# Expert loop fully unrolled, with token lists and row gathers moved two experts ahead and one token buffer per expert

A Trainium2 kernel in raw Bass, reviewed for correctness before it was run.

## The reference

~~~python
import numpy as np
import jax
import jax.numpy as jnp
def _softmax(x, axis=-1):
    return jax.nn.softmax(x, axis=axis)
def _gelu(x):
    return jax.nn.gelu(x, approximate=True)
def _silu(x):
    return jax.nn.silu(x)
def _sigmoid(x):
    return jax.nn.sigmoid(x)
def _layernorm(x, axis=-1, eps=1e-05):
    m = jnp.mean(x, axis=axis, keepdims=True)
    v = jnp.var(x, axis=axis, keepdims=True)
    return (x - m) / jnp.sqrt(v + eps)
def _scatter_add(tgt, idx, src, axis=0):
    return tgt.at[idx].add(src)
def _segment_sum(src, seg, n):
    return jax.ops.segment_sum(src, seg, n)
kernel_name = 'mk_lm_tower_d1_tok_ids1024_r4_df337a'
def setup_inputs(seed: int=0):
    np.random.seed(seed)
    _w = jnp.asarray
    def _rec_inputs():
        import jax
        import jax.numpy as jnp
        _rk = jax.random.key(seed)
        x = jax.random.randint(jax.random.fold_in(_rk, 1), (8, 512), 0, 7999, jnp.int32)
        return x
    x = _rec_inputs()
    def _L0_tok_setup():
        import jax, jax.numpy as jnp
        import numpy as np
        VOCAB = 8000
        EMBED = 256
        key = jax.random.key(seed)
        k_ids, k_w = jax.random.split(key)
        token_ids = jax.random.randint(k_ids, (4, 512), 0, VOCAB, dtype=jnp.int64 if jax.config.jax_enable_x64 else jnp.int32)
        weight = jax.random.truncated_normal(k_w, -3.0, 3.0, (VOCAB, EMBED), dtype=jnp.float32)
        return {'token_ids': token_ids, 'weight': weight}
    _L0_tok_all = _L0_tok_setup()
    _L0_tok_in = {k: v for k, v in _L0_tok_all.items() if k in ('weight',)}
    del _L0_tok_all
    def _L0_attn_setup():
        import jax, jax.numpy as jnp
        import numpy as np
        INF_APPROX = 1e+30
        ROTARY_BASE = 10000.0
        D_HEAD = 128
        def _rope(x, base=ROTARY_BASE):
            _, length, _, width = x.shape
            half = width // 2
            positions = jnp.arange(length, dtype=x.dtype)
            dims = jnp.arange(half, dtype=x.dtype)
            ang_freqs = jnp.power(base, -dims / half)
            radians = positions[:, None] * ang_freqs[None, :]
            cos = jnp.cos(radians)[None, :, None, :]
            sin = jnp.sin(radians)[None, :, None, :]
            even, odd = jnp.split(x, 2, axis=-1)
            return jnp.concatenate([even * cos - odd * sin, even * sin + odd * cos], axis=-1)
        key = jax.random.key(seed)
        k1, k2, k3, k4, k5 = jax.random.split(key, 5)
        B, T, M, H, D = (2, 1024, 256, 8, 128)
        n_layer = 24
        x = jax.random.normal(k1, (B, T, M), dtype=jnp.float32)
        std_qkv = M ** (-0.5)
        std_o = (M * 2 * n_layer) ** (-0.5)
        w_aq = jnp.zeros((M, H, D), dtype=jnp.float32)
        w_ak = std_qkv * jax.random.normal(k3, (M, H, D), dtype=jnp.float32)
        w_av = std_qkv * jax.random.normal(k4, (M, H, D), dtype=jnp.float32)
        w_ao = std_o * jax.random.normal(k5, (H, D, M), dtype=jnp.float32)
        return {'x': x, 'w_aq': w_aq, 'w_ak': w_ak, 'w_av': w_av, 'w_ao': w_ao}
    _L0_attn_all = _L0_attn_setup()
    _L0_attn_in = {k: v for k, v in _L0_attn_all.items() if k in ('w_aq', 'w_ak', 'w_av', 'w_ao')}
    del _L0_attn_all
    def _L0_ffn_setup():
        import jax, jax.numpy as jnp
        import numpy as np
        from math import ceil
        CAPACITY_FACTOR = 2.0
        MIN_CAPACITY = 4
        key = jax.random.key(seed)
        ks = jax.random.split(key, 4)
        B, S, D, Di, E = (4, 512, 256, 1024, 8)
        x = jax.random.normal(ks[0], (B, S, D), dtype=jnp.float32)
        Wr = jax.random.normal(ks[1], (D, E), dtype=jnp.float32) * D ** (-0.5)
        W1 = jax.random.normal(ks[2], (E, D, Di), dtype=jnp.float32) * D ** (-0.5)
        b1 = jnp.zeros((E, Di), dtype=jnp.float32)
        W2 = jax.random.normal(ks[3], (E, Di, D), dtype=jnp.float32) * Di ** (-0.5)
        b2 = jnp.zeros((E, D), dtype=jnp.float32)
        return {'x': x, 'Wr': Wr, 'W1': W1, 'b1': b1, 'W2': W2, 'b2': b2}
    _L0_ffn_all = _L0_ffn_setup()
    _L0_ffn_in = {k: v for k, v in _L0_ffn_all.items() if k in ('Wr', 'W1', 'b1', 'W2', 'b2')}
    del _L0_ffn_all
    return {'x': x, 'L0_tok_weight': _L0_tok_in['weight'], 'L0_attn_w_aq': _L0_attn_in['w_aq'], 'L0_attn_w_ak': _L0_attn_in['w_ak'], 'L0_attn_w_av': _L0_attn_in['w_av'], 'L0_attn_w_ao': _L0_attn_in['w_ao'], 'L0_ffn_Wr': _L0_ffn_in['Wr'], 'L0_ffn_W1': _L0_ffn_in['W1'], 'L0_ffn_b1': _L0_ffn_in['b1'], 'L0_ffn_W2': _L0_ffn_in['W2'], 'L0_ffn_b2': _L0_ffn_in['b2']}
def reference(x, L0_tok_weight, L0_attn_w_aq, L0_attn_w_ak, L0_attn_w_av, L0_attn_w_ao, L0_ffn_Wr, L0_ffn_W1, L0_ffn_b1, L0_ffn_W2, L0_ffn_b2):
    import jax
    import jax.numpy as jnp
    def _L0_tok_ref(token_ids, weight):
        import jax, jax.numpy as jnp
        import numpy as np
        VOCAB = 8000
        EMBED = 256
        return jnp.take(weight, token_ids, axis=0)
    def _L0_attn_ref(x, w_aq, w_ak, w_av, w_ao):
        import jax, jax.numpy as jnp
        import numpy as np
        INF_APPROX = 1e+30
        ROTARY_BASE = 10000.0
        D_HEAD = 128
        def _rope(x, base=ROTARY_BASE):
            _, length, _, width = x.shape
            half = width // 2
            positions = jnp.arange(length, dtype=x.dtype)
            dims = jnp.arange(half, dtype=x.dtype)
            ang_freqs = jnp.power(base, -dims / half)
            radians = positions[:, None] * ang_freqs[None, :]
            cos = jnp.cos(radians)[None, :, None, :]
            sin = jnp.sin(radians)[None, :, None, :]
            even, odd = jnp.split(x, 2, axis=-1)
            return jnp.concatenate([even * cos - odd * sin, even * sin + odd * cos], axis=-1)
        B, T, M = x.shape
        q = jnp.einsum('btm,mhd->bthd', x, w_aq)
        k = jnp.einsum('btm,mhd->bthd', x, w_ak)
        v = jnp.einsum('btm,mhd->bthd', x, w_av)
        q = _rope(q)
        k = _rope(k)
        s = jnp.einsum('bihd,bjhd->bhij', q, k) / D_HEAD
        i = jnp.arange(T)[:, None]
        j = jnp.arange(T)[None, :]
        mask = (i < j).astype(x.dtype)[None, None, :, :]
        s = s - jnp.asarray(INF_APPROX, x.dtype) * mask
        p = jax.nn.softmax(s, axis=-1)
        o = jnp.einsum('bhij,bjhd->bihd', p, v)
        r = jnp.einsum('bihd,hdm->bim', o, w_ao)
        return r
    def _L0_ffn_ref(x, Wr, W1, b1, W2, b2):
        import jax, jax.numpy as jnp
        import numpy as np
        from math import ceil
        CAPACITY_FACTOR = 2.0
        MIN_CAPACITY = 4
        B, S, D = x.shape
        E = Wr.shape[1]
        N = B * S
        k = max(MIN_CAPACITY, ceil(N * CAPACITY_FACTOR / E))
        xt = x.reshape(N, D)
        scores = jax.nn.softmax(xt @ Wr, axis=-1)
        G, idx = jax.lax.top_k(scores.T, k)
        X_in = xt[idx]
        h = jax.nn.gelu(jnp.einsum('ekd,edh->ekh', X_in, W1) + b1[:, None, :], approximate=False)
        X_e = jnp.einsum('ekh,ehd->ekd', h, W2) + b2[:, None, :]
        contrib = (G[..., None] * X_e).reshape(E * k, D)
        out = jnp.zeros((N, D), dtype=x.dtype).at[idx.reshape(-1)].add(contrib)
        return out.reshape(B, S, D)
    h = _L0_tok_ref(x, L0_tok_weight)
    h = h + _L0_attn_ref(_layernorm(h, axis=-1), L0_attn_w_aq, L0_attn_w_ak, L0_attn_w_av, L0_attn_w_ao)
    h = h + _L0_ffn_ref(_layernorm(h, axis=-1), L0_ffn_Wr, L0_ffn_W1, L0_ffn_b1, L0_ffn_W2, L0_ffn_b2)
    return h
_drawn_inputs = setup_inputs
def setup_inputs(seed=0):
    import zlib
    import numpy as np
    out = dict(_drawn_inputs(seed))
    spreads = {'L0_attn_w_aq': (0.0, 0.675), 'L0_ffn_b1': (0.0, 0.267), 'L0_ffn_b2': (0.0, 0.1)}
    factors = {'L0_attn_w_ak': 5.539}
    for name, (base, spread) in spreads.items():
        noise = np.random.default_rng([zlib.crc32(name.encode()), seed]).standard_normal(out[name].shape)
        drawn = base * np.exp(spread * noise) if base else spread * noise
        out[name] = jnp.asarray(drawn.astype(out[name].dtype))
    for name, factor in factors.items():
        out[name] = (out[name] * factor).astype(out[name].dtype)
    return out
~~~

## The kernel before

This version passed the check below.

Parts that the change does not touch are left out, as marked.

~~~python
import concourse.bass as bass
from concourse import mybir
from concourse.alu_op_type import AluOpType as ALU
from contextlib import ExitStack
F32 = mybir.dt.float32
F32R = mybir.dt.float32r
BF16 = mybir.dt.bfloat16
I32 = mybir.dt.int32
ACT = mybir.ActivationFunctionType
AX = mybir.AxisListType
P = 128
B, T, M = 8, 512, 256
H, D = 8, 128
VOCAB = 8000
N = B * T
TB = T // P
KT = M // P
NB = N // P
E, DI, TOPK = 8, 1024, 1024
EPS = 1e-5
ROWS = [(3, 0, 0, 0), (2, 1, 0, 512), (0, 1, 384, 896), (1, 0, 0, 1024)]
P_COL = {ib: col for ib, _, _, col in ROWS}
ROW_AT = {ib: k for k, (ib, _, _, _) in enumerate(ROWS)}
P_COLS = sum((ib + 1) * P for ib in range(TB))
PT_COL = {0: 0, 1: 512, 2: 896, 3: 1152}
T_FILLS = [([(2, 2), (2, 3), (3, 3)], 896), ([(0, 0), (0, 1), (0, 2), (0, 3)], 0),
           ([(1, 1), (1, 2), (1, 3)], 512)]
V_SLOT = {0: [0, 1], 1: [2], 2: [3], 3: [4], 4: [5], 5: [6], 6: [7], 7: []}
def build_attention(nc, a, ident, h2, x2, wr, shared):
    ctx = ExitStack()
    with ctx:
        def sb(name, shape, dt=F32):
            return ctx.enter_context(nc.sbuf_tensor(name, shape, dt))
        def sem(name):
            return ctx.enter_context(nc.semaphore(name))
# ... lines 36 to 65 left out
        bank = [ctx.enter_context(nc.psum_tensor(f"bank{i}", [P, 512], F32)) for i in range(8)]
# ... lines 67 to 75 left out
        block = ctx.enter_context(nc.Block())
        def after(eng, name, count):
            if isinstance(count, int) and count <= 0:
                return
            eng.wait_ge(s[name], count)
        def alone(eng):
            eng.sem_inc(s["apart"], 1)
        def batches(eng, body):
            body(0, range(8), lambda h: h >= 0)
            with eng.Fori(1, B - 1) as b:
# ... lines 86 to 94 left out
        def _(sp):
# ... lines 96 to 106 left out
            def store_h2(b):
                after(sp, "r_evac", b + 1)
                sp.dma_start(out_b[:, bass.ds(b * TB, TB), :], h2[:]).then_inc(s["h2_out"], 16)
            def store_x2(b):
                after(sp, "x2_ready", TB * (b + 1))
                sp.dma_start(rows_b[:, bass.ds(b * TB, TB), 0:M], x2[:, bass.ds(b * TB, TB), :])\
                    .then_inc(s["x2_out"], 16)
            def body(b, slots, ok):
                if not (isinstance(b, int) and b == 0):
                    store_h2(b - 1)
# ... lines 117 to 126 left out
        def _(pool):
            nc.gpsimd.memset(neg_half[:], -0.5).then_inc(s["consts"], 1)
            def gather(b, blocks):
                after(pool, "ids_in", (b + 1) * 16)
                after(pool, "res_in", b * 16)
# ... lines 132 to 173 left out
            rsqrt(0)
            def body(b, slots, ok):
                for h in slots:
                    n = b * H + h
# ... lines 178 to 200 left out
        def _(act):
# ... lines 202 to 246 left out
            hi_of(w_o[0][:], wraw_o, "w_hi")
            def body(b, slots, ok):
                for h in slots:
                    n = b * H + h
# ... lines 251 to 280 left out
        def _(dve):
# ... lines 282 to 360 left out
            def layernorm2(b, h, half):
                if isinstance(b, int) and b == 0 or h >= H:
                    return
                if h == 3:
# ... lines 365 to 376 left out
            low_of(w_qkv["v"][1][:], wraw["v"], w_qkv["v"][0][:], "w_lo")
            def body(b, slots, ok):
                for h in slots:
                    n = b * H + h
# ... lines 381 to 386 left out
                    if live:
                        rope(b, h, "k")
                    if isinstance(b, int) and b == 0 and h == 0:
                        after(dve, "w_hi", 7)
                        low_of(w_o[1][:], wraw_o, w_o[0][:], "w_lo")
# ... lines 392 to 425 left out
                    if h == 2 and ok(h - 3):
                        evacuate(b - 1)
                    if h == 3 and not (isinstance(b, int) and b == 0):
                        aggregate2(b - 1)
                    if h == 10:
                        evacuate(b)
                    if len(slots) == H and h == 6:
                        normalise(b + 1)
            batches(dve, body)
        @block.tensor
        def _(pe):
            PARTS = [(0, 0), (0, 1), (1, 0)]
            def products(out, pairs, start=True, stop=True):
                todo = [(l[i], r[j]) for l, r in pairs for i, j in PARTS]
                for c, (l, r) in enumerate(todo):
# ... lines 441 to 443 left out
            def xt(b):
                after(pe, "xn_ready", b + 1)
                for kt in range(KT):
                    after(pe, "k_rope" if kt else "q_rope", b * H)
                    for tb in range(TB):
                        last = nc.tensor.transpose(proj_ps[kt][:, tb * P:(tb + 1) * P],
                                                   xn[:, tb, kt * P:(kt + 1) * P], ident[:])
                    last.then_inc(s["xt_tr"], 1)
            def project(b, h, x):
                n = b * H + h
                ps = proj_ps[0 if x == "q" else 1]
                if h == 0:
                    after(pe, "xt_lo", KT * (b + 1))
                elif x == "q":
                    after(pe, "v_lo", 2 * TB * b + V_SLOT[h - 1][-1] + 1)
                elif h == 1:
                    after(pe, "v_lo", 2 * TB * b + 2)
                else:
                    after(pe, "k_rope", n)
                products(ps[:], [([w[:, kt, h * D:(h + 1) * D] for w in w_qkv[x]],
                                  [t[:, kt, :] for t in xT]) for kt in range(KT)])\
                    .then_inc(s[f"{x}_proj"], 1)
            def values(b, h, i):
                n = b * H + h
                g, jb = divmod(V_SLOT[h][i], TB)
                after(pe, "k_rope" if i else "q_rope", n + 1)
                products(proj_ps[i][:], [([t[:, kt, jb * P:(jb + 1) * P] for t in xT],
                                          [w[:, kt, g * 512:(g + 1) * 512] for w in w_qkv["v"]])
                                         for kt in range(KT)]).then_inc(s["v_proj"], 1)
            def scores(b, h, ks):
                n = b * H + h
                for k in ks:
# ... lines 476 to 480 left out
                    last = nc.tensor.matmul(s_ps[bk][:, pc + ib * P:pc + w], ident_bf[:], mask_bf[:],
                                            start=False, stop=True)
                last.then_inc(s["s_done"], 1)
            def turn(b, h, f):
                n = b * H + h
                after(pe, "o_lo" if f == 1 else "t_lo", n if f == 1 else 3 * n + f // 2)
                for c, (jb, ib) in enumerate(T_FILLS[f][0]):
                    col = P_COL[ib] + jb * P
# ... lines 489 to 491 left out
            def weigh(b, h):
# ... lines 493 to 495 left out
                after(pe, "v_lo", 2 * TB * b + TB * (g + 1) if 0 <= h < H
                      else 2 * TB * (b - 1) + TB * (g + 1))
                order = [0, 2, 3, 1]
                for jb in order:
# ... lines 500 to 508 left out
            def output(b, h, half):
                n = b * H + h
                hh = h % H
                after(pe, "o_lo", n + 1)
                if isinstance(b, int) and b == 0 and h == 0:
                    pe.wait_ge(s["w_lo"], 4)
                if hh == 0:
                    after(pe, "r_evac", b if h >= 0 else b - 1)
                for ib in (2 * half, 2 * half + 1):
                    last = products(r_ps[half][:, (ib % 2) * M:(ib % 2 + 1) * M],
# ... lines 519 to 525 left out
            xt(0)
            def body(b, slots, ok):
                for h in slots:
                    n = b * H + h
                    live = ok(h) and h < H
                    if live:
                        if isinstance(b, int) and b == 0 and h == 0:
                            pe.wait_ge(s["w_lo"], 1)
                        project(b, h, "q")
                        if isinstance(b, int) and b == 0 and h == 0:
                            pe.wait_ge(s["w_lo"], 2)
                        project(b, h, "k")
# ... lines 538 to 549 left out
                    if live:
                        if isinstance(b, int) and b == 0 and h == 0:
                            pe.wait_ge(s["w_lo"], 3)
                        for i in range(len(V_SLOT[h])):
# ... lines 554 to 566 left out
                    if ok(h - 2):
                        turn(b, h - 2, 2)
            batches(pe, body)
LIST_A = 32
CH = TOPK // P
HALF = 512
DT = DI // P
ROW = M + E
def build_router(nc, a, ident, h2, x2, wr, score, score_rows, shared):
    ctx = ExitStack()
    with ctx:
        def sb(name, shape, dt=F32):
            return ctx.enter_context(nc.sbuf_tensor(name, shape, dt))
        NG = NB // TB
# ... lines 581 to 587 left out
        x_ps = [[ctx.enter_context(nc.psum_tensor(f"rx{i}{kt}", [P, TB * P], F32))
                 for kt in range(KT)] for i in range(2)]
        lT_ps = [ctx.enter_context(nc.psum_tensor(f"r_lT_ps{i}", [E, TB * P], F32))
                 for i in range(2)]
        l_ps = ctx.enter_context(nc.psum_tensor("r_logits", [P, NB, E], F32))
        names = "r_tr r_copy0 r_copy1 r_logitsT r_lT r_logits_done r_step r_exp r_score r_const r_aggr r_eps r_rstd".split()
        s = {n: ctx.enter_context(nc.semaphore(n)) for n in names} | shared
# ... lines 595 to 606 left out
        def _(pool):
            nc.gpsimd.memset(neg_half[:], -0.5).then_inc(s["r_const"], 1)
            pool.wait_ge(s["r_const"], 1)
            pool.wait_ge(s["r_aggr"], 1)
            nc.gpsimd.tensor_scalar(rstd[:], mean_var[:, :, 1], EPS, None, ALU.add)\
                .then_inc(s["r_eps"], 1)
            pool.wait_ge(s["r_eps"], 1)
# ... lines 614 to 705 left out
def build_experts(nc, a, ident, score, shared):
    ctx = ExitStack()
    with ctx:
        def sb(name, shape, dt=F32):
            return ctx.enter_context(nc.sbuf_tensor(name, shape, dt))
        def ps(name, shape=(P, 512)):
            return ctx.enter_context(nc.psum_tensor(name, list(shape), F32))
        groups_f, groups = sb("groups_f", [P, 2, P]), sb("groups", [P, 2, P], BF16)
        EH = 2
        scoreT = sb("scoreT", [P, EH, P])
        least = sb("least", [P, EH], I32)
        step_bits = sb("step_bits", [P, 3, EH], I32)
        step_f = sb("step_f", [P, EH])
        cand = sb("cand", [P, 3, EH], I32)
        hits = sb("hits", [P, 3, EH, P], BF16)
        count_bf = sb("count_bf", [P, 3, EH], BF16)
        enough = sb("enough", [P, 3, EH])
        steps = sb("steps", [P, EH])
        steps_i = sb("steps_i", [P, EH], I32)
        above, equal = sb("above", [P, EH, P]), sb("equal", [P, EH, P])
        chosen = sb("chosen", [P, EH, P])
# ... lines 727 to 729 left out
        all_ones = sb("all_ones", [P, P])
        place = sb("place", [P, E, NB], I32)
        place_a, place_b = sb("place_a", [P, E, NB], I32), sb("place_b", [P, E, NB], I32)
        at_a, at_b = sb("at_a", [P, E, NB], BF16), sb("at_b", [P, E, NB], BF16)
        iota_i = sb("iota_i", [P, LIST_A], I32)
        iota32 = sb("iota32", [P, LIST_A], BF16)
        blk_i = sb("blk_i", [P, NB], I32)
        blk_no = sb("blk_no", [P, NB], BF16)
        tok_i = sb("tok_i", [P, 1], I32)
        tok_no = sb("tok_no", [P, 1])
        hot_a = sb("hot_a", [P, NB, LIST_A], BF16)
        hot_b = sb("hot_b", [P, NB, 3, LIST_A], BF16)
        list_tok = sb("list_tok", [LIST_A, LIST_A])
        list_f = sb("list_f", [LIST_A, LIST_A])
        tokens = [sb(f"tokens{i}", [P, CH], I32) for i in range(2)]
        raw1, raw2 = sb("raw1", [P, KT, DI]), sb("raw2", [P, DT, M])
        w1 = [[sb(f"w1_{i}{p}", [P, KT, DI], F32R) for p in ("hi", "lo")] for i in range(2)]
        w2 = [[sb(f"w2_{i}{p}", [P, DT, M], F32R) for p in ("hi", "lo")] for i in range(2)]
        b1_rows = sb("b1_rows", [E * DT, P])
        b1 = sb("b1", [P, E * DT])
        b1_e = [sb(f"b1_e{i}", [P, DT]) for i in range(2)]
        b2 = sb("b2", [P, E, M])
        got = [sb(f"got{i}", [P, CH, ROW]) for i in range(2)]
        gate = [sb(f"gate{i}", [P, CH]) for i in range(2)]
        xT = [[sb(f"e_xT{i}{p}", [P, KT, TOPK], F32R) for p in ("hi", "lo")] for i in range(2)]
        hid = sb("hid", [P, 2, HALF])
        hT = [sb(f"hT_{p}", [P, 4, HALF], F32R) for p in ("hi", "lo")]
# ... lines 757 to 763 left out
        s = {n: ctx.enter_context(nc.semaphore(n)) for n in names} | shared
        block = ctx.enter_context(nc.Block())
        def after(eng, name, count):
            if isinstance(count, int) and count <= 0:
                return
            eng.wait_ge(s[name], count)
        def alone(eng):
            eng.sem_inc(s["e_apart"], 1)
        STEPS = 2 * DT
        RING = 4
        ITERATIONS = 15
        LAG = 2
        def experts(eng, body):
            for i in range(2):
                body(i, i, True)
            with eng.Fori(1, E // 2 - 1) as j:
                for i in range(2):
                    body(j * 2 + i, i, True)
            for i in range(2):
                body(E - 2 + i, i, i == 0)
        def wide(x):
            return x.unsqueeze(2).to_broadcast([P, E, NB])
        @block.sync
        def _(sp):
            sp.dma_start(groups_f[:], a["groups"][:, :, :]).then_inc(s["c_in"], 16)
            sp.dma_start(b1_rows[:], a["b1"].rearrange("e (t p) -> (e t) p", p=P))\
                .then_inc(s["c_in"], 16)
            sp.dma_start(b2[:], a["b2"].rearrange("(o e) m -> o e m", o=1).to_broadcast([P, E, M]))\
                .then_inc(s["b2_in"], 16)
            def load(e):
                after(sp, "w_lo2", 2 * e)
                sp.dma_start(raw1[:], a["w1"][e].rearrange("(t p) n -> p t n", p=P))\
                    .then_inc(s["raw_in"], 16)
                sp.dma_start(raw2[:], a["w2"][e].rearrange("(t p) m -> p t m", p=P))\
                    .then_inc(s["raw_in"], 16)
            load(0)
            experts(sp, lambda e, i, more: load(e + 1) if more else None)
            for half in range(2):
                sp.wait_ge(s[f"added{half}"], 16 * TB * E)
        @block.gpsimd
        def _(pool):
            nc.gpsimd.iota(iota_i[:], [[1, LIST_A]], base=0, channel_multiplier=0)\
                .then_inc(s["c_const"], 1)
            nc.gpsimd.iota(blk_i[:], [[1, NB]], base=0, channel_multiplier=0)\
                .then_inc(s["c_const"], 1)
            nc.gpsimd.iota(tok_i[:], [[1, 1]], base=0, channel_multiplier=1)\
                .then_inc(s["c_const"], 1)
            nc.gpsimd.memset(all_ones[:], 1.0).then_inc(s["c_const"], 1)
            nc.gpsimd.memset(least[:], 0).then_inc(s["c_const"], 1)
            nc.gpsimd.memset(step_f[:], float(1 << 28)).then_inc(s["c_const"], 1)
            for k in range(3):
                nc.gpsimd.memset(step_bits[:, k, :], (k + 1) << 28).then_inc(s["c_const"], 1)
            def gather(e, i):
                after(pool, "tok_ready", e + 1)
                after(pool, "e_xt_tr", 4 * (e - 1))
                after(pool, "gate_ready", e - 1)
                alone(pool)
                for c in range(CH):
                    pool.indirect_dma_start(got[i][:, c, :], None, a["rows"][:, :],
                                            bass.IndirectOffsetOnAxis(tokens[i][:, c:c + 1], 0))\
                        .then_inc(s[f"rows_in{c // TB}"], 16)
            def add(e, i, half):
                u = 2 * e + half
                after(pool, "gate_ready", e + 1)
                after(pool, "y_b2", 2 * u + 2)
                alone(pool)
                for c in range(TB):
                    nc.gpsimd.tensor_scalar(y[half][:, c, :], y[half][:, c, :],
                                            gate[i][:, TB * half + c:TB * half + c + 1], 1.0,
                                            ALU.mult, ALU.mult).then_inc(s["y_gated"], 1)
                if half == 0:
                    for k in range(2):
                        after(pool, f"added{k}", 16 * TB * e)
                for c in range(TB):
                    after(pool, "y_gated", TB * u + c + 1)
                    alone(pool)
                    pool.indirect_dma_start(a["out"][:, :],
                                            bass.IndirectOffsetOnAxis(
                                                tokens[i][:, TB * half + c:TB * half + c + 1], 0),
                                            y[half][:, c, :], None, compute_op=ALU.add)\
                        .then_inc(s[f"added{half}"], 16)
            pool.wait_ge(s["score_out"], 16)
            gather(0, 0)
            def body(e, i, more):
                if not (isinstance(e, int) and e == 0):
                    add(e - 1, 1 - i, 1)
                if more:
                    gather(e + 1, 1 - i)
                add(e, i, 0)
            experts(pool, body)
            add(E - 1, 1, 1)
        @block.vector
        def _(dve):
            step = [0]
            def chained(ins):
                step[0] += 1
                ins.then_inc(s["c_step"], 1)
                dve.wait_ge(s["c_step"], step[0])
            dve.wait_ge(s["c_const"], 9)
            nc.vector.tensor_copy(iota32[:], iota_i[:]).then_inc(s["l_chain"], 1)
# ... lines 864 to 870 left out
            nc.vector.tensor_copy(b1[:], l_ps[:, 0:E * DT]).then_inc(s["b1_ready"], 1)
            with dve.Fori(0, ITERATIONS) as r:
                dve.wait_ge(s["l_chain"], r * 4 + 1)
                nc.vector.tensor_tensor(cand[:], step_bits[:],
                                        least[:].unsqueeze(1).to_broadcast([P, 3, EH]),
                                        ALU.bitwise_or).then_inc(s["l_chain"], 1)
                dve.wait_ge(s["l_chain"], r * 4 + 2)
                with nc.allow_low_precision(reason="counts up to 128 are exact in bfloat16"):
                    for k in range(3):
                        for g in range(EH):
                            last = nc.vector.tensor_scalar(
                                hits[:, k, g, :], scoreT[:, g, :],
                                cand[:, k, g:g + 1].bitcast(F32), None, ALU.is_ge, ALU.add,
                                accum_out=count_bf[:, k, g:g + 1])
                last.then_inc(s["counted"], 1)
                nc.vector.tensor_scalar(step_bits[:], step_bits[:], 2, None,
                                        ALU.logical_shift_right)
                dve.wait_ge(s["totalled"], r + 1)
                for g in range(EH):
                    last = nc.vector.tensor_scalar(
                        enough[:, :, g], l_ps[:, 0:3 * EH].rearrange("p (k g) -> p k g", g=EH)[:, :, g],
                        float(TOPK), None, ALU.is_ge, ALU.add, accum_out=steps[:, g:g + 1])
                last.then_inc(s["l_chain"], 1)
                dve.wait_ge(s["l_chain"], r * 4 + 3)
                nc.vector.tensor_tensor(steps_i[:], steps[:], step_f[:], ALU.mult)\
                    .then_inc(s["l_chain"], 1)
                dve.wait_ge(s["l_chain"], r * 4 + 4)
                nc.vector.tensor_scalar(step_f[:], step_f[:], 0.25, None, ALU.mult)
                nc.vector.tensor_tensor(least[:], least[:], steps_i[:], ALU.bitwise_or)\
                    .then_inc(s["l_chain"], 1)
            dve.wait_ge(s["l_chain"], ITERATIONS * 4 + 1)
            def mark(out, op):
                with nc.allow_low_precision(reason="counts up to 128 are exact in bfloat16"):
                    for g in range(EH):
                        last = nc.vector.tensor_scalar(out[:, g, :], scoreT[:, g, :],
                                                       least[:, g:g + 1].bitcast(F32), None,
                                                       op, ALU.add, accum_out=count_bf[:, 0, g:g + 1])
                return last
# ... lines 909 to 926 left out
            chained(nc.vector.tensor_tensor(chosen[:], chosen[:], above[:], ALU.add))
            with nc.allow_low_precision(reason="counts up to 128 are exact in bfloat16"):
                nc.vector.tensor_reduce(count_bf[:, 0, :], chosen[:], AX.X, ALU.add)\
                    .then_inc(s["marked"], 1)
# ... lines 931 to 934 left out
            chained(nc.vector.tensor_scalar(place[:].rearrange("p e b -> p (e b)"),
                                            x_ps[:, 0:E * NB], 4.0 * TOPK - 1.0, None, ALU.add))
            chained(nc.vector.tensor_scalar(place_a[:], place[:], 5, None, ALU.logical_shift_right))
            chained(nc.vector.tensor_scalar(place_b[:], place[:], LIST_A - 1, None, ALU.bitwise_and))
            nc.vector.tensor_copy(at_a[:], place_a[:])
            chained(nc.vector.tensor_copy(at_b[:], place_b[:]))
            chain0 = ITERATIONS * 4 + 1
            def one_hots(e):
                after(dve, "listed", e)
                wide_iota = iota32[:].unsqueeze(1).to_broadcast([P, NB, LIST_A])
                def spread(x):
                    return x[:, bass.ds(e, 1), :].rearrange("p o b -> p (o b)").unsqueeze(2)\
                        .to_broadcast([P, NB, LIST_A])
                nc.vector.tensor_tensor(hot_a[:], spread(at_a), wide_iota, ALU.is_equal)
                nc.vector.tensor_tensor(hot_b[:, :, 0, :], spread(at_b), wide_iota, ALU.is_equal)\
                    .then_inc(s["l_chain"], 1)
                dve.wait_ge(s["l_chain"], e * 3 + (chain0 + 1))
                nc.vector.tensor_scalar(hot_b[:, :, 1, :], hot_b[:, :, 0, :], tok_no[:, 0:1], None,
                                        ALU.mult)
                nc.vector.tensor_tensor(hot_b[:, :, 2, :], hot_b[:, :, 0, :],
                                        blk_no[:].unsqueeze(2).to_broadcast([P, NB, LIST_A]),
                                        ALU.mult).then_inc(s["hot_ready"], 1)
            def write_list(e, i):
                after(dve, "listed", e + 1)
                for k in range(2):
                    after(dve, f"added{k}", 16 * TB * (e - 1))
                nc.vector.tensor_copy(list_tok[:], l_ps[0:LIST_A, 0:LIST_A]).then_inc(s["l_chain"], 1)
                dve.wait_ge(s["l_chain"], e * 3 + (chain0 + 2))
                nc.vector.scalar_tensor_tensor(list_f[:], l_ps[0:LIST_A, LIST_A:2 * LIST_A], float(P),
                                               list_tok[:], ALU.mult, ALU.add)\
                    .then_inc(s["l_chain"], 1)
                dve.wait_ge(s["l_chain"], e * 3 + (chain0 + 3))
                for q in range(P // LIST_A):
                    last = nc.vector.tensor_copy(
                        tokens[i][q * LIST_A:(q + 1) * LIST_A, :],
                        list_f[:].rearrange("a (c q) -> a q c", q=P // LIST_A)[:, q, :])
                last.then_inc(s["tok_ready"], 1)
            def low(out, in_, hi, name):
                nc.vector.tensor_tensor(out, in_, hi.bitcast(F32), ALU.subtract)\
                    .then_inc(s[name], 1)
            def split_weights(e, i, which):
                raw, w = ((raw1, w1), (raw2, w2))[which]
                after(dve, "w_hi2", 2 * e + which + 1)
                low(w[i][1][:], raw[:], w[i][0][:], "w_lo2")
            def first_bias(e, i):
                after(dve, "b1_ready", e + 1)
                after(dve, "h_hi", STEPS * (e - 1))
                nc.vector.tensor_scalar(b1_e[i][:], b1[:, bass.ds(e * DT, DT)], 1.0, None, ALU.mult)\
                    .then_inc(s["b1_ready"], 1)
            def gates(e, i):
                for half in range(2):
                    after(dve, f"rows_in{half}", 16 * TB * (e + 1))
                after(dve, "y_gated", CH * (e - 1))
                nc.vector.tensor_scalar(gate[i][:],
                                        got[i][:, :, bass.ds(e + M, 1)].rearrange("p c o -> p (c o)"),
                                        1.0, None, ALU.mult).then_inc(s["gate_ready"], 1)
            def xt_low(e, i, f):
                g, kt = divmod(f, 2)
# ... lines 993 to 995 left out
            def results(e, half):
                u = 2 * e + half
                after(dve, "down_done", DT * (u + 1))
                after(dve, f"added{half}", 16 * TB * e)
                for k in range(2):
                    nc.vector.tensor_tensor(
                        y[half][:, 2 * k:2 * k + 2, :],
                        y_ps[half][k][:].rearrange("p (c m) -> p c m", m=M),
                        b2[:, bass.ds(e, 1), :].to_broadcast([P, 2, M]), ALU.add)\
                        .then_inc(s["y_b2"], 1)
            dve.wait_ge(s["b2_in"], 16)
            one_hots(0)
            write_list(0, 0)
            first_bias(0, 0)
            split_weights(0, 0, 0)
            split_weights(0, 0, 1)
            for f in range(2):
                xt_low(0, 0, f)
            def body(e, i, more):
                for t in range(STEPS):
                    k = e * STEPS + t
                    if more and t >= 12:
                        xt_low(e + 1, 1 - i, t - 12)
                    if more and t == 15:
                        gates(e + 1, 1 - i)
                    if isinstance(e, int) and e == 0 and t in (3, 4):
                        xt_low(0, 0, t - 1)
                    if isinstance(e, int) and e == 0 and t == 4:
                        gates(0, 0)
                    after(dve, "h_hi", k + 1)
                    low(hT[1][:, t % RING, :], hid[:, t % 2, :],
                        hT[0][:, t % RING, :], "h_lo")
                    if t == LAG and not (isinstance(e, int) and e == 0):
                        results(e - 1, 1)
                    if t == DT + LAG:
                        results(e, 0)
                    if more:
                        if t == 0:
                            one_hots(e + 1)
                        if t == 5:
                            write_list(e + 1, 1 - i)
                            first_bias(e + 1, 1 - i)
                        if t in (6, 8):
                            split_weights(e + 1, 1 - i, (t - 6) // 2)
            experts(dve, body)
            results(E - 1, 1)
        @block.scalar
        def _(act):
            def hi_of(out, in_, name):
                nc.scalar.activation(out, in_, ACT.Copy).then_inc(s[name], 1)
            def split_weights(e, i, which):
                raw, w = ((raw1, w1), (raw2, w2))[which]
                after(act, "raw_in", 32 * (e + 1))
                after(act, "down_done", STEPS * (e - 1))
                hi_of(w[i][0][:], raw[:], "w_hi2")
            def xt_high(e, i, f):
                g, kt = divmod(f, 2)
                after(act, "e_xt_tr", 4 * e + f + 1)
                after(act, "up_done", STEPS * (e - 1))
                hi_of(xT[i][0][:, kt, g * HALF:(g + 1) * HALF], x_ps[:], "e_xt_hi")
            split_weights(0, 0, 0)
            split_weights(0, 0, 1)
            for f in range(2):
                xt_high(0, 0, f)
            def body(e, i, more):
                after(act, "b1_ready", e + 2)
                for t in range(STEPS):
                    k = e * STEPS + t
                    if more and t >= 12:
                        xt_high(e + 1, 1 - i, t - 12)
                    if isinstance(e, int) and e == 0 and t in (3, 4):
                        xt_high(0, 0, t - 1)
                    bias = b1_e[i][:, t % DT:t % DT + 1]
                    after(act, "up_done", k + 1)
                    after(act, "h_lo", k - 1)
                    nc.scalar.activation(hid[:, t % 2, :], up_ps[t % 2][:], ACT.Gelu, bias=bias)
                    after(act, "down_done", k - (RING - 1))
                    nc.scalar.activation(hT[0][:, t % RING, :], up_ps[t % 2][:], ACT.Gelu,
                                         bias=bias).then_inc(s["h_hi"], 1)
                    if more:
                        if t in (5, 7):
                            split_weights(e + 1, 1 - i, (t - 5) // 2)
            experts(act, body)
        @block.tensor
        def _(pe):
            PARTS = [(0, 0), (0, 1), (1, 0)]
# ... lines 1082 to 1085 left out
            def total(which, out):
                return nc.tensor.matmul(out, groups[:, which, :],
                                        count_bf[:].rearrange("p k g -> p (k g)")
                                        [:, 0:out.shape[1]], start=True, stop=True)
            turn_halves(x_ps, score[:].rearrange("p (g e) b -> p g (e b)", g=EH))
            pe.wait_ge(s["c_in"], 32)
            nc.tensor.transpose(l_ps[:, 0:E * DT], b1_rows[:], ident[0:E * DT, 0:E * DT])\
                .then_inc(s["b1_tr"], 1)
            pe.wait_ge(s["b1_ready"], 1)
            with pe.Fori(0, ITERATIONS) as r:
                pe.wait_ge(s["counted"], r + 1)
                total(0, l_ps[:, 0:3 * EH]).then_inc(s["totalled"], 1)
# ... lines 1098 to 1103 left out
            turn_halves(x_ps, rank)
            def write_list(e):
                after(pe, "hot_ready", e + 1)
                after(pe, "tok_ready", e)
                for t in range(NB):
                    last = nc.tensor.matmul(l_ps[0:LIST_A, 0:2 * LIST_A], hot_a[:, t, :],
                                            hot_b[:, t, 1:3, :].rearrange("p k b -> p (k b)"),
                                            start=t == 0, stop=t == NB - 1)
# ... lines 1112 to 1131 left out
            def down(e, i, t):
                k = e * STEPS + t
                half, dt = divmod(t, DT)
                if dt == 0:
                    after(pe, "y_b2", e * 4 + 2 * half - 2)
                after(pe, "h_lo", k + 1)
                for c in range(TB):
                    for n, (x, z) in enumerate(PARTS):
                        last = nc.tensor.matmul(
                            y_ps[half][c // 2][:, (c % 2) * M:(c % 2 + 1) * M],
                            hT[x][:, t % RING, c * P:(c + 1) * P], w2[i][z][:, dt, :],
                            start=dt == 0 and c % 2 == 0 and n == 0,
                            stop=dt == DT - 1 and c % 2 == 1 and n == 2)
                last.then_inc(s["down_done"], 1)
            write_list(0)
            for f in range(2):
                turn(0, 0, f)
            def body(e, i, more):
                for t in range(STEPS):
                    if t == 0:
                        after(pe, "e_xt_lo", 4 * e + 2)
                        after(pe, "w_lo2", 2 * e + 2)
                    if t == DT:
                        after(pe, "e_xt_lo", 4 * e + 4)
                    up(e, i, t)
                    if t >= LAG:
                        down(e, i, t - LAG)
                    elif not (isinstance(e, int) and e == 0):
                        down(e - 1, 1 - i, STEPS + t - LAG)
                    if more and t == 2:
                        write_list(e + 1)
                    if more and 11 <= t < 15:
                        turn(e + 1, 1 - i, t - 11)
                    if isinstance(e, int) and e == 0 and t in (2, 3):
                        turn(0, 0, t)
            experts(pe, body)
            for t in range(LAG):
                down(E - 1, 1, STEPS + t - LAG)
def build(nc, a):
    ctx = ExitStack()
    with ctx:
        def sb(name, shape):
            return ctx.enter_context(nc.sbuf_tensor(name, shape, F32))
        score, score_rows = sb("score", [P, E, NB]), sb("score_rows", [P, NB, E])
        ident = sb("ident", [P, P])
        shared = {n: ctx.enter_context(nc.semaphore(n))
                  for n in "wr_in x2_ready h2_out x2_out score_out".split()}
        with (nc.sbuf_tensor("x2", [P, NB, M], F32) as x2, nc.sbuf_tensor("h2", [P, TB, M], F32) as h2,
              nc.sbuf_tensor("wr", [P, KT, E], F32) as wr):
# ... lines 1181 to 1183 left out
def kernel(x, L0_tok_weight, L0_attn_w_aq, L0_attn_w_ak, L0_attn_w_av, L0_attn_w_ao,
           L0_ffn_Wr, L0_ffn_W1, L0_ffn_b1, L0_ffn_W2, L0_ffn_b2):
    import numpy as np
    import concourse.bacc as bacc
    from concourse.bass_utils import run_bass_kernel_spmd
    half = D // 2
    freqs = np.power(np.float32(10000.0), -np.arange(half, dtype=np.float32) / np.float32(half))
    angles = np.arange(T, dtype=np.float32)[None, :] * freqs[:, None].astype(np.float32)
    cos, sin = np.cos(angles), np.sin(angles)
    rope = np.stack([np.concatenate([cos, cos]), np.concatenate([-sin, sin])], 1)
    i = np.arange(P)
    later = i[None, :] > i[:, None]
    same = i[None, :] // NB == i[:, None] // NB
    arrays = {
        "ids": np.ascontiguousarray(x.reshape(B, TB, P).transpose(0, 2, 1)),
# ... lines 1199 to 1208 left out
    a = {k: nc.dram_tensor(f"in_{k}", v.shape, mybir.dt.from_np(v.dtype), kind="ExternalInput").ap()
         for k, v in arrays.items()}
    a["out"] = nc.dram_tensor("out_0", (N, M), F32, kind="ExternalOutput").ap()
    a["rows"] = nc.dram_tensor("routed_rows", (N, ROW), F32, kind="Internal").ap()
# ... lines 1213 to 1216 left out
~~~

## The change

The change starts the routed-row gathers earlier, so that the next expert's rows are already in SBUF when TensorE wants to transpose them. Each expert gets its own `tokens` buffer. List writing therefore no longer waits for earlier scatter-adds, and lists 0 and 1 are built before the main loop. The eight experts are unrolled in Python, with a `more2` flag for work that runs two experts ahead.

~~~diff
--- before.py
+++ after.py
@@ -740,9 +740,9 @@
         hot_a = sb("hot_a", [P, NB, LIST_A], BF16)
         hot_b = sb("hot_b", [P, NB, 3, LIST_A], BF16)
         list_tok = sb("list_tok", [LIST_A, LIST_A])
         list_f = sb("list_f", [LIST_A, LIST_A])
-        tokens = [sb(f"tokens{i}", [P, CH], I32) for i in range(2)]
+        tokens = [sb(f"tokens{e}", [P, CH], I32) for e in range(E)]
         raw1, raw2 = sb("raw1", [P, KT, DI]), sb("raw2", [P, DT, M])
         w1 = [[sb(f"w1_{i}{p}", [P, KT, DI], F32R) for p in ("hi", "lo")] for i in range(2)]
         w2 = [[sb(f"w2_{i}{p}", [P, DT, M], F32R) for p in ("hi", "lo")] for i in range(2)]
         b1_rows = sb("b1_rows", [E * DT, P])
@@ -773,15 +773,10 @@
         RING = 4
         ITERATIONS = 15
         LAG = 2
         def experts(eng, body):
-            for i in range(2):
-                body(i, i, True)
-            with eng.Fori(1, E // 2 - 1) as j:
-                for i in range(2):
-                    body(j * 2 + i, i, True)
-            for i in range(2):
-                body(E - 2 + i, i, i == 0)
+            for e in range(E):
+                body(e, e % 2, e + 1 < E, e + 2 < E)
         def wide(x):
             return x.unsqueeze(2).to_broadcast([P, E, NB])
         @block.sync
         def _(sp):
@@ -796,9 +791,9 @@
                     .then_inc(s["raw_in"], 16)
                 sp.dma_start(raw2[:], a["w2"][e].rearrange("(t p) m -> p t m", p=P))\
                     .then_inc(s["raw_in"], 16)
             load(0)
-            experts(sp, lambda e, i, more: load(e + 1) if more else None)
+            experts(sp, lambda e, i, more, more2: load(e + 1) if more else None)
             for half in range(2):
                 sp.wait_ge(s[f"added{half}"], 16 * TB * E)
         @block.gpsimd
         def _(pool):
@@ -819,9 +814,9 @@
                 after(pool, "gate_ready", e - 1)
                 alone(pool)
                 for c in range(CH):
                     pool.indirect_dma_start(got[i][:, c, :], None, a["rows"][:, :],
-                                            bass.IndirectOffsetOnAxis(tokens[i][:, c:c + 1], 0))\
+                                            bass.IndirectOffsetOnAxis(tokens[e][:, c:c + 1], 0))\
                         .then_inc(s[f"rows_in{c // TB}"], 16)
             def add(e, i, half):
                 u = 2 * e + half
                 after(pool, "gate_ready", e + 1)
@@ -838,18 +833,19 @@
                     after(pool, "y_gated", TB * u + c + 1)
                     alone(pool)
                     pool.indirect_dma_start(a["out"][:, :],
                                             bass.IndirectOffsetOnAxis(
-                                                tokens[i][:, TB * half + c:TB * half + c + 1], 0),
+                                                tokens[e][:, TB * half + c:TB * half + c + 1], 0),
                                             y[half][:, c, :], None, compute_op=ALU.add)\
                         .then_inc(s[f"added{half}"], 16)
             pool.wait_ge(s["score_out"], 16)
             gather(0, 0)
-            def body(e, i, more):
-                if not (isinstance(e, int) and e == 0):
+            gather(1, 1)
+            def body(e, i, more, more2):
+                if e > 0:
                     add(e - 1, 1 - i, 1)
-                if more:
-                    gather(e + 1, 1 - i)
+                if more2:
+                    gather(e + 2, i)
                 add(e, i, 0)
             experts(pool, body)
             add(E - 1, 1, 1)
         @block.vector
@@ -955,19 +951,17 @@
                                         blk_no[:].unsqueeze(2).to_broadcast([P, NB, LIST_A]),
                                         ALU.mult).then_inc(s["hot_ready"], 1)
             def write_list(e, i):
                 after(dve, "listed", e + 1)
-                for k in range(2):
-                    after(dve, f"added{k}", 16 * TB * (e - 1))
                 nc.vector.tensor_copy(list_tok[:], l_ps[0:LIST_A, 0:LIST_A]).then_inc(s["l_chain"], 1)
                 dve.wait_ge(s["l_chain"], e * 3 + (chain0 + 2))
                 nc.vector.scalar_tensor_tensor(list_f[:], l_ps[0:LIST_A, LIST_A:2 * LIST_A], float(P),
                                                list_tok[:], ALU.mult, ALU.add)\
                     .then_inc(s["l_chain"], 1)
                 dve.wait_ge(s["l_chain"], e * 3 + (chain0 + 3))
                 for q in range(P // LIST_A):
                     last = nc.vector.tensor_copy(
-                        tokens[i][q * LIST_A:(q + 1) * LIST_A, :],
+                        tokens[e][q * LIST_A:(q + 1) * LIST_A, :],
                         list_f[:].rearrange("a (c q) -> a q c", q=P // LIST_A)[:, q, :])
                 last.then_inc(s["tok_ready"], 1)
             def low(out, in_, hi, name):
                 nc.vector.tensor_tensor(out, in_, hi.bitcast(F32), ALU.subtract)\
@@ -1006,13 +1000,15 @@
             dve.wait_ge(s["b2_in"], 16)
             one_hots(0)
             write_list(0, 0)
             first_bias(0, 0)
+            one_hots(1)
+            write_list(1, 1)
             split_weights(0, 0, 0)
             split_weights(0, 0, 1)
             for f in range(2):
                 xt_low(0, 0, f)
-            def body(e, i, more):
+            def body(e, i, more, more2):
                 for t in range(STEPS):
                     k = e * STEPS + t
                     if more and t >= 12:
                         xt_low(e + 1, 1 - i, t - 12)
@@ -1028,13 +1024,15 @@
                     if t == LAG and not (isinstance(e, int) and e == 0):
                         results(e - 1, 1)
                     if t == DT + LAG:
                         results(e, 0)
+                    if more2:
+                        if t == 0:
+                            one_hots(e + 2)
+                        if t == 5:
+                            write_list(e + 2, i)
                     if more:
-                        if t == 0:
-                            one_hots(e + 1)
                         if t == 5:
-                            write_list(e + 1, 1 - i)
                             first_bias(e + 1, 1 - i)
                         if t in (6, 8):
                             split_weights(e + 1, 1 - i, (t - 6) // 2)
             experts(dve, body)
@@ -1056,9 +1054,9 @@
             split_weights(0, 0, 0)
             split_weights(0, 0, 1)
             for f in range(2):
                 xt_high(0, 0, f)
-            def body(e, i, more):
+            def body(e, i, more, more2):
                 after(act, "b1_ready", e + 2)
                 for t in range(STEPS):
                     k = e * STEPS + t
                     if more and t >= 12:
@@ -1143,11 +1141,12 @@
                             start=dt == 0 and c % 2 == 0 and n == 0,
                             stop=dt == DT - 1 and c % 2 == 1 and n == 2)
                 last.then_inc(s["down_done"], 1)
             write_list(0)
+            write_list(1)
             for f in range(2):
                 turn(0, 0, f)
-            def body(e, i, more):
+            def body(e, i, more, more2):
                 for t in range(STEPS):
                     if t == 0:
                         after(pe, "e_xt_lo", 4 * e + 2)
                         after(pe, "w_lo2", 2 * e + 2)
@@ -1157,10 +1156,10 @@
                     if t >= LAG:
                         down(e, i, t - LAG)
                     elif not (isinstance(e, int) and e == 0):
                         down(e - 1, 1 - i, STEPS + t - LAG)
-                    if more and t == 2:
-                        write_list(e + 1)
+                    if more2 and t == 2:
+                        write_list(e + 2)
                     if more and 11 <= t < 15:
                         turn(e + 1, 1 - i, t - 11)
                     if isinstance(e, int) and e == 0 and t in (2, 3):
                         turn(0, 0, t)
~~~

## The check

The check is the build for the chip, then a run in the instruction-level simulator with its race detector on. The run must end, and the outputs must be finite and agree with the reference within bounds. The ways it can end:

A. it passes
B. a data race: two accesses to the same memory (SBUF, PSUM or DRAM) that nothing orders, a PSUM bank conflict among them
C. a semaphore race: a wait that different increments can meet, or an increment or clear that is not ordered with a wait and can change what the wait sees
D. deadlock or hang: instructions wait on each other for ever, whether the build finds the cycle, the simulator stops, or the run times out
E. NaN or inf turns up in an output or on the way
F. wrong values: finite, but they differ from the reference by more than the check allows
G. a read of memory that was never written or still holds another tile's data, or an access out of bounds
H. the build refuses the kernel: no space, an operand or instruction that the hardware rules do not allow, or a check of the builder such as low-precision accumulation
I. the chip stops the program with an error

## The review, before the run

**Gather completion counts (`rows_in0`, `rows_in1`): least trusted.** Each `gather(e, i)` issues eight indirect DMAs, four on each of the two semaphores, so one expert adds 64 to each. `gates` waits for `16 * TB * (e + 1)` on both. The transposes in `turn`, whose body is left out, must wait on the same counts.

Such a count identifies expert e only if gather e+1 cannot add to it before gather e has landed.

- In the old code, `gather(e + 1)` waited for `tok_ready` e+2. VectorE raised that in `write_list(e + 1)` at t == 5 of body e.
- `gates(e)` comes earlier in VectorE's order: t == 4 for expert 0, otherwise t == 15 of the previous body. It has already waited for 64*(e+1) on both semaphores. So `tok_ready` carried the ordering between gathers.
- In the new code, `write_list(1, 1)` runs in the prologue, before any `gates`. `gather(1, 1)` directly follows `gather(0, 0)`. Its waits are `tok_ready` 2, `e_xt_tr` 0 and `gate_ready` 0, and the last two are skipped by `count <= 0`.
- Nothing makes gather 1 wait for gather 0 to land. The wait for `rows_in0` >= 64 can be met by three DMAs of gather 0 and one of gather 1.
- Steady state has the same hole. `gather(e + 2, i)` waits for `e_xt_tr` 4*(e+1) and `gate_ready` e+1, which prove only that expert e's rows landed. Its `tok_ready` e+3 comes at t == 5 of body e, before `gates(e + 1)` at t == 15. Gathers e+1 and e+2 can therefore both be in flight when expert e+1's count is awaited.

Sharing the Pool queue does not repair this. The Trainium skill's DMA page says DMAs on one queue are not ordered in completion, and asks for one semaphore per in-flight slot. The old code keeps to that style: separate `rows_in` and `added` semaphores per half, and `raw_in` awaited only at the full 32 per expert. A race detector should object to this wait. The possible early read of `got` is its consequence.

**`got` reuse.** Gather e overwrites expert e-2's rows after `e_xt_tr` 4*(e-1) and `gate_ready` e-1. Both readers are finished. Safe.

**`tokens`.** There is one buffer per expert, written once and read after `tok_ready`. Dropping the `added` waits from `write_list` is therefore sound. Six more buffers of 32 bytes per partition add 192 bytes, and a rough sum of the visible tiles leaves several KiB free.

**`hot_a`, `hot_b`, `l_ps`, `list_f`.** `one_hots(e)` waits for `listed` e, and TensorE's `write_list(e)` waits for `hot_ready` e+1 and `tok_ready` e. The lists are still produced in order 0 to 7. Safe.

**`l_chain`.** The count is 61 after the search, then three per expert in order. `one_hots(1)` waits for `3 + chain0 + 1` = 65, after 64 from expert 0 and its own increment. Correct.

**Deadlock.** VectorE's prologue needs `listed` 2. TensorE supplies it after `hot_ready` 2 and `tok_ready` 1, before `turn(0, 0, f)`. Pool's `gather(2, 0)` needs `tok_ready` 3, `e_xt_tr` 4 and `gate_ready` 1, all reached by step 5 of body 0 without Pool's later work. `gather(3, 1)` in body 1 resolves likewise. No cycle.

**Scatter-adds.** `add(e, i, 0)` waits for both `added` semaphores at 64*e, so accumulating DMAs of different experts stay apart. `y` reuse still waits in `results`. Unchanged.

**Unrolling.** All five engine bodies accept the fourth argument, including the lambda on sync. `more` covers experts 0 to 6 and `more2` 0 to 5, giving eight lists and eight gathers. All indices are Python integers.

**Numerics and initialisation.** No arithmetic changes. `got[1]` is fully written by gather 1 before its legitimate reads.

Chances: A 14%, B 8%, C 72%, D 2%, E 0.5%, F 1%, G 1%, H 1%, I 0.5%.

Forecast: C.

## The result

The version failed with a semaphore race.

~~~text
SemaphoreRace: Pool (I-5417) increments semaphore 192:rows_in0 from 64 to 80 and is not ordered after PE (I-7598)'s wait for it >= 64, which can be met by Pool (I-5391) (incremented it to 16), Pool (I-5394) (incremented it to 32), Pool (I-5397) (incremented it to 48), Pool (I-5400) (incremented it to 64) and also by Pool (I-5394) (incremented it to 32), Pool (I-5397) (incremented it to 48), Pool (I-5400) (incremented it to 64) and this update: on hardware the wait may pass after either.
~~~

## The repair

A later version passed the same check. Against the failing version:

~~~diff
--- before.py
+++ after.py
@@ -754,19 +754,19 @@
         xT = [[sb(f"e_xT{i}{p}", [P, KT, TOPK], F32R) for p in ("hi", "lo")] for i in range(2)]
         hid = sb("hid", [P, 2, HALF])
         hT = [sb(f"hT_{p}", [P, 4, HALF], F32R) for p in ("hi", "lo")]
         y = [sb(f"y{i}", [P, TB, M]) for i in range(2)]
         up_ps = [ps("up0"), ps("up1")]
         y_ps = [[ps("y00"), ps("y01")], [ps("y10"), ps("y11")]]
         x_ps, l_ps = ps("x_ps"), ps("l_ps")
         names = """c_in b2_in c_const c_step counted totalled marked ranked turned b1_tr b1_ready
             raw_in w_hi2 w_lo2 up_done down_done h_hi h_lo e_xt_tr e_xt_hi e_xt_lo hot_ready listed
-            tok_ready rows_in0 rows_in1 gate_ready y_b2 y_gated added0 added1 l_chain e_apart""".split()
+            tok_ready rows_in00 rows_in01 rows_in10 rows_in11 gate_ready y_b2 y_gated added0 added1 l_chain e_apart""".split()
         s = {n: ctx.enter_context(nc.semaphore(n)) for n in names} | shared
         block = ctx.enter_context(nc.Block())
         def after(eng, name, count):
             if isinstance(count, int) and count <= 0:
                 return
             eng.wait_ge(s[name], count)
         def alone(eng):
             eng.sem_inc(s["e_apart"], 1)
         STEPS = 2 * DT
@@ -810,19 +810,19 @@
                 nc.gpsimd.memset(step_bits[:, k, :], (k + 1) << 28).then_inc(s["c_const"], 1)
             def gather(e, i):
                 after(pool, "tok_ready", e + 1)
                 after(pool, "e_xt_tr", 4 * (e - 1))
                 after(pool, "gate_ready", e - 1)
                 alone(pool)
                 for c in range(CH):
                     pool.indirect_dma_start(got[i][:, c, :], None, a["rows"][:, :],
                                             bass.IndirectOffsetOnAxis(tokens[e][:, c:c + 1], 0))\
-                        .then_inc(s[f"rows_in{c // TB}"], 16)
+                        .then_inc(s[f"rows_in{c // TB}{i}"], 16)
             def add(e, i, half):
                 u = 2 * e + half
                 after(pool, "gate_ready", e + 1)
                 after(pool, "y_b2", 2 * u + 2)
                 alone(pool)
                 for c in range(TB):
                     nc.gpsimd.tensor_scalar(y[half][:, c, :], y[half][:, c, :],
                                             gate[i][:, TB * half + c:TB * half + c + 1], 1.0,
                                             ALU.mult, ALU.mult).then_inc(s["y_gated"], 1)
@@ -971,19 +971,19 @@
                 after(dve, "w_hi2", 2 * e + which + 1)
                 low(w[i][1][:], raw[:], w[i][0][:], "w_lo2")
             def first_bias(e, i):
                 after(dve, "b1_ready", e + 1)
                 after(dve, "h_hi", STEPS * (e - 1))
                 nc.vector.tensor_scalar(b1_e[i][:], b1[:, bass.ds(e * DT, DT)], 1.0, None, ALU.mult)\
                     .then_inc(s["b1_ready"], 1)
             def gates(e, i):
                 for half in range(2):
-                    after(dve, f"rows_in{half}", 16 * TB * (e + 1))
+                    after(dve, f"rows_in{half}{i}", 16 * TB * (e // 2 + 1))
                 after(dve, "y_gated", CH * (e - 1))
                 nc.vector.tensor_scalar(gate[i][:],
                                         got[i][:, :, bass.ds(e + M, 1)].rearrange("p c o -> p (c o)"),
                                         1.0, None, ALU.mult).then_inc(s["gate_ready"], 1)
             def xt_low(e, i, f):
                 g, kt = divmod(f, 2)
                 after(dve, "e_xt_hi", 4 * e + f + 1)
                 cols = slice(g * HALF, (g + 1) * HALF)
                 low(xT[i][1][:, kt, cols], x_ps[:], xT[i][0][:, kt, cols], "e_xt_lo")
@@ -1104,19 +1104,19 @@
                 after(pe, "hot_ready", e + 1)
                 after(pe, "tok_ready", e)
                 for t in range(NB):
                     last = nc.tensor.matmul(l_ps[0:LIST_A, 0:2 * LIST_A], hot_a[:, t, :],
                                             hot_b[:, t, 1:3, :].rearrange("p k b -> p (k b)"),
                                             start=t == 0, stop=t == NB - 1)
                 last.then_inc(s["listed"], 1)
             def turn(e, i, f):
                 g, kt = divmod(f, 2)
-                after(pe, f"rows_in{g}", 16 * TB * (e + 1))
+                after(pe, f"rows_in{g}{i}", 16 * TB * (e // 2 + 1))
                 after(pe, "e_xt_lo", 4 * e + f)
                 for c in range(TB):
                     last = nc.tensor.transpose(x_ps[:, c * P:(c + 1) * P],
                                                got[i][:, TB * g + c, kt * P:(kt + 1) * P], ident[:])
                 last.then_inc(s["e_xt_tr"], 1)
             def up(e, i, t):
                 k = e * STEPS + t
                 half, dt = divmod(t, DT)
                 after(pe, "h_hi", k - 1)
~~~

## Why

**The fault.** `gather` raises one semaphore per half, whichever expert it serves: `.then_inc(s[f"rows_in{c // TB}"], 16)`. With CH = 8 and TB = 4, each gather adds four times 16, that is 64, to `rows_in0` and 64 to `rows_in1`. The readers ask only for a running total. `turn` has `after(pe, f"rows_in{g}", 16 * TB * (e + 1))`, and `gates` has the same count with `half`.

That total stands for "expert e's rows have landed" only while the next gather cannot yet add to it. The change removed that condition.

**Before the change.** `gather(1)` waited for `tok_ready` 2, which VectorE raised in `write_list(1)` at `t == 5` of body 0. On VectorE, `gates(0, 0)` at `t == 4` comes first and waits for 64 on both semaphores. All of gather 0 had therefore landed before gather 1 was issued. On TensorE, `turn(0, 0, 0)` and `turn(0, 0, 1)`, the waits on `rows_in0`, also stood before `write_list(1)`, without which that list could not be made.

**After the change.**
- TensorE runs `write_list(0)` and `write_list(1)`, and only then `turn(0, 0, f)`.
- VectorE runs `write_list(1, 1)` in its prologue, before any `gates`.
- Pool runs `gather(0, 0)` and then `gather(1, 1)`. The second waits for `tok_ready` 2. Its other two counts are 0 and are skipped by `count <= 0`.
- Neither `tok_ready` 2 nor Pool's own order says that gather 0 has landed, or that TensorE has passed its wait.

**The message.** The first four increments of `rows_in0`, to 16, 32, 48 and 64, are c = 0 to 3 of `gather(0, 0)`. The fifth, from 64 to 80, is c = 0 of `gather(1, 1)`. A wait for 64 with e = 0 and g = 0 belongs to `turn(0, 0, 0)` or `turn(0, 0, 1)`; the message does not say which. Four increments meet it, and the tool names two such sets: all four of gather 0, or the last three of gather 0 with the first of gather 1. In the second set, I-5391's rows need not be in `got[0]`.

By the code, the hole recurs in the loop. `gather(e + 2, i)` waits for `e_xt_tr` 4*(e+1) and `gate_ready` e+1, which cover expert e and not expert e+1. The run stopped at the first case and reported none of these later ones.

**The repair.** All its lines belong to one cure.
- The names line replaces two semaphores by four, one per half and per `got` buffer.
- `gather` increments `rows_in{c // TB}{i}`.
- `gates` and `turn` wait on that semaphore for `16 * TB * (e // 2 + 1)`.

Expert e is number e//2 + 1 among those of its parity, so the counts are 64, 128, 192 and 256.

The next increment of the same semaphore comes from `gather(e + 2, i)`. Its waits, `after(pool, "e_xt_tr", 4 * (e - 1))` and `after(pool, "gate_ready", e - 1)`, written for its own expert number, become 4*(e+1) and e+1. They prove that all four turns and the gates of expert e are done. Those waits were already there to protect `got`, and now they order the semaphore as well.

This is a cure and not a silencing, because each total can now be met only by the right DMAs. The two-ahead gathers stay.

**Not settled.** The evidence does not show whether a transpose in the failing run actually read rows early, or what wrong values would have followed.

## On a chip

It can do harm on a chip: TensorE or VectorE may read `got` before one of its expert's gathers has landed, and so use whatever bytes the buffer held as rows or gates, and nothing in the code shown would report it. The Trainium skill, page "DMA: Bandwidth & Descriptors", reports stale data seen on trn2 when two DMAs in flight shared one semaphore, and asks for one semaphore per in-flight slot. That this kernel would show it is not run.

## The review in hindsight

The review named the cause and the letter. The deciding step was to ask what had kept gather e+1 behind gather e. It found the answer in VectorE's order, `gates` before `write_list`, and then saw that "`write_list(1, 1)` runs in the prologue, before any `gates`" and that the other two waits of `gather(1, 1)` are skipped by `count <= 0`.

Its sentence that the wait can be met "by three DMAs of gather 0 and one of gather 1" is the second set in the tool's message. It also checked that program order on the Pool queue does not stand in for completion.

The steady-state hole it describes follows from the code, though the run stopped before reporting it. No real flaw stands out.

## What to carry to other kernels

When a change issues DMAs further ahead, check every semaphore whose running total the consumers await. A total identifies one transfer only if the next transfer on that semaphore is ordered after the wait, or after the earlier transfer has landed. A wait on something else, here a list's readiness, may have been what supplied that order, and raising its signal earlier takes the order away even though the wait stays in place. Give each buffer in flight its own semaphore, with its count advancing by a fixed amount per use of that buffer, and check that the waits guarding the buffer's reuse come after every consumer's wait on that count.
